# A change to a kernel

A Trainium2 kernel in raw Bass. Each change is traced through the code before it is run; then its result is given, and at the end why.

## The inputs

From the reference program:

~~~python
kernel_name = 'mk_adaln_ffn_d1_seqx_r4_f74301'
_drawn_inputs = setup_inputs
def setup_inputs(seed: int=0):
    np.random.seed(seed)
    _w = jnp.asarray
    def _rec_inputs():
        import jax
        import jax.numpy as jnp
        _rk = jax.random.key(seed)
        x = -1.394e-06 + 0.9999 * jax.random.normal(jax.random.fold_in(_rk, 1), (16, 256, 512), jnp.float32)
        _lenS = 256 - jax.random.randint(jax.random.fold_in(_rk, 7), (16,), 0, max(1, 256 // 4) + 1, jnp.int32)
        _lenS2 = 256 - jax.random.randint(jax.random.fold_in(_rk, 8), (16,), 0, max(1, 256 // 4) + 1, jnp.int32)
        cond_2048 = -0.00499425 + 1.0058 * jax.random.normal(jax.random.fold_in(_rk, 11), (16, 512), jnp.float32)
        return (x, cond_2048)
    x, cond_2048 = _rec_inputs()
    def _L0_cond_setup():
        import jax, jax.numpy as jnp
        import numpy as np
        B, T, D = (16, 128, 512)
        key = jax.random.key(seed)
        k0, k1, k2, k3 = jax.random.split(key, 4)
        scale = 1.0 / np.sqrt(D)
        return {'initial_state': jax.random.normal(k0, (B, D), jnp.float32), 'inputs': jax.random.normal(k1, (B, T, D), jnp.float32), 'W_ih': jax.random.normal(k2, (D, 3 * D), jnp.float32) * scale, 'W_hh': jax.random.normal(k3, (D, 3 * D), jnp.float32) * scale, 'b_ih': jnp.zeros((3 * D,), jnp.float32), 'b_hh': jnp.zeros((3 * D,), jnp.float32)}
    _L0_cond_all = _L0_cond_setup()
    _L0_cond_in = {k: v for k, v in _L0_cond_all.items() if k in ('W_ih', 'W_hh', 'b_ih', 'b_hh')}
    del _L0_cond_all
    def _L0_ffn_setup():
        import jax, jax.numpy as jnp
        import numpy as np
        IN_F, OUT_F = (512, 512)
        N_EXPERTS, RANK, TOP_K = (8, 128, 2)
        key = jax.random.key(seed)
        k_x, k_r, k_a, k_b = jax.random.split(key, 4)
        hidden_states = jax.random.normal(k_x, (4, 1024, IN_F), dtype=jnp.float32)
        router_w = jax.random.normal(k_r, (IN_F, N_EXPERTS), dtype=jnp.float32) * IN_F ** (-0.5)
        Wa = jax.random.normal(k_a, (N_EXPERTS, IN_F, RANK), dtype=jnp.float32) * IN_F ** (-0.5)
        Wb = jax.random.normal(k_b, (N_EXPERTS, RANK, OUT_F), dtype=jnp.float32) * RANK ** (-0.5)
        return {'hidden_states': hidden_states, 'router_w': router_w, 'Wa': Wa, 'Wb': Wb}
    _L0_ffn_all = _L0_ffn_setup()
    _L0_ffn_in = {k: v for k, v in _L0_ffn_all.items() if k in ('router_w', 'Wa', 'Wb')}
    del _L0_ffn_all
    return {'x': x, 'cond_2048': cond_2048, 'L0_cond_W_ih': _L0_cond_in['W_ih'], 'L0_cond_W_hh': _L0_cond_in['W_hh'], 'L0_cond_b_ih': _L0_cond_in['b_ih'], 'L0_cond_b_hh': _L0_cond_in['b_hh'], 'L0_ffn_router_w': _L0_ffn_in['router_w'], 'L0_ffn_Wa': _L0_ffn_in['Wa'], 'L0_ffn_Wb': _L0_ffn_in['Wb']}
def setup_inputs(seed=0):
    import zlib
    import numpy as np
    out = dict(_drawn_inputs(seed))
    spreads = {'L0_cond_b_ih': (0.0, 0.1), 'L0_cond_b_hh': (0.0, 0.1)}
    factors = {}
    for name, (base, spread) in spreads.items():
        noise = np.random.default_rng([zlib.crc32(name.encode()), seed]).standard_normal(out[name].shape)
        drawn = base * np.exp(spread * noise) if base else spread * noise
        out[name] = jnp.asarray(drawn.astype(out[name].dtype))
    for name, factor in factors.items():
        out[name] = (out[name] * factor).astype(out[name].dtype)
    return out
~~~

## The kernel

This version passes the check below. Parts that the changes do not touch are left out, as marked.

~~~python
from contextlib import ExitStack
import concourse.bass as bass
from concourse import mybir
F32 = mybir.dt.float32
F16 = mybir.dt.float16
BF16 = mybir.dt.bfloat16
U32 = mybir.dt.uint32
ALU = mybir.AluOpType
ACT = mybir.ActivationFunctionType
P = 128
PART_SCALE = 128.0
PROD_SCALE = PART_SCALE * PART_SCALE
TERMS = ((0, 0), (0, 1), (1, 0))
NORM_FLOOR = 1e-12
HN, RG, ZG = 0, 1, 2
def wait(eng, sem, value):
    if value > 0:
        eng.wait_ge(sem, value)
def gru_moe_kernel(nc, x, cond, W_ih, W_hh, b_ih, b_hh, router_w, Wa, Wb, out):
    B, T, D = x.shape
    NE, _, R = Wa.shape
    K = D // P
    S = P // B
    NB = T // S
    DOWN, SPLIT, UP, ADD = S + 1, S + 1, S + 4, S + 5
    YB = 6
    FIRST = 3
# ... lines 28 to 30 left out
    with ExitStack() as ctx:
        def sb(name, shape, dt=F32):
            return ctx.enter_context(nc.sbuf_tensor(name, shape, dt))
        def ps(name, shape):
            return ctx.enter_context(nc.psum_tensor(name, shape, F32))
        def sem(name):
            return ctx.enter_context(nc.semaphore(name))
# ... lines 38 to 61 left out
        XIN, XS = 5, 3
# ... lines 63 to 69 left out
        HB = 3
# ... lines 71 to 93 left out
        top_no = sb("top_no", [P, 8])
        gap = sb("gap", [P, 2])
        wt = sb("wt", [P, 2])
        wts = sb("wts", [P, 2])
        pick = sb("pick", [P, 2, NE])
        comb = sb("comb", [P, NE])
        y32 = sb("y32", [P, P])
        y = sb("y", [P, YB, 2, P], F16)
        acc = sb("acc", [P, D])
        outb = sb("outb", [P, D])
        gates = [ps(f"gates{i}", [P, 4 * P]) for i in range(2)]
        pairs = [ps(f"pairs{i}", [P, 4 * P]) for i in range(2)]
        ybanks = [ps(f"ybank{i}", [P, 4 * P]) for i in range(2)]
        obanks = [ps(f"obank{i}", [P, 4 * P]) for i in range(2)]
        LAST, LEFT = T - S, T - UP
        last_o = pairs + obanks + gates[0:1]
        first_banks = [obanks[0], ybanks[0], obanks[1]]
        def z_at(n):
            return gates[(n + 1) % 2][:, 2 * P:3 * P]
        def y_at(m):
            return ybanks[m % 2][:, 0:P]
        def router_at(f):
            return (ybanks[0] if f < NB - 1 else gates[1])[:, P:P + NE + 1]
        def o_at(m):
            return obanks[m % 2] if m < LEFT else last_o[(m - LEFT) % len(last_o)]
# ... lines 119 to 125 left out
        wih_loaded = [sem(f"wih{k}_loaded") for k in range(K)]
# ... lines 127 to 141 left out
        pair_done = sem("pair_done")
        primed = sem("primed")
        seeded = sem("seeded")
        gi_turned = sem("gi_turned")
        z_seeded = sem("z_seeded")
# ... lines 147 to 173 left out
        y32_ready = sem("y32_ready")
        ylo_ready = sem("ylo_ready")
# ... lines 176 to 180 left out
        N_CONST = 18
        def upper_half(part):
            return sqs[:, part, :].bitcast(BF16).rearrange("p (c h) -> p c h", h=2)[:, :, 1]
        SQ_STEPS, TOP_STEPS, RN_STEPS, COMB_STEPS = 4, 2, 2, 4
        SPLITS = []
# ... lines 186 to 197 left out
        N_IH_SPLITS = len(SPLITS)
        for k in range(K):
            split_hh(k)
        N_GRU_SPLITS = len(SPLITS)
        def half_of(half):
            return slice(half * NE // 2, (half + 1) * NE // 2)
        def split_wa(half):
            for k in range(K):
                src = wa32[k][:, half_of(half), :]
                parts = [wa[:, p, k, half_of(half), :] for p in range(2)]
                SPLITS.append((wa_loaded[half][k], 16, src, parts[0], [(src, parts[0], parts[1])]))
        def split_wb(e):
            src = wb32[:, e, :]
            SPLITS.append((wb_loaded[e], 16, src, wb[:, 0, e, :], [(src, wb[:, 0, e, :], wb[:, 1, e, :])]))
        SPLITS.append((rw_loaded, 16, rw32[:, :, :], rw[:, 0, :, :],
                       [(rw32[:, :, :], rw[:, 0, :, :], rw[:, 1, :, :])]))
        N_RW_SPLITS = len(SPLITS)
        wb_split_at, wa_split_at = {}, {}
        for half in range(2):
            split_wa(half)
            wa_split_at[half * NE // 2] = len(SPLITS)
        for e in range(NE):
            split_wb(e)
            wb_split_at[e] = len(SPLITS)
        def splits_before(n):
            return sum(len(SPLITS[i][4]) for i in range(n))
        X_AT = 5
        LEAD = 2
        def past(n):
            return n // S % HB
        block = ctx.enter_context(nc.Block())
        @block.sync
        def _(sp):
            def load_first(b):
                sp.dma_start(xin[:, b % XIN, :], x_blocks[b]).then_inc(first_loaded[b], 16)
            def load_x(b, half):
                wait(sp, acc_done, (b - XIN) * NE + 1)
                sp.dma_start(xin[half * P // 2:(half + 1) * P // 2, b % XIN, :],
                             x_blocks[b, half * S // 2:(half + 1) * S // 2]).then_inc(xin_loaded[b % 2], 16)
# ... lines 237 to 240 left out
            def store(f, half):
                sp.wait_ge(acc_done, (f + 1) * NE)
                sp.dma_start(out_blocks[f, half * S // 2:(half + 1) * S // 2], outb[half * P // 2:(half + 1) * P // 2, :]
                             ).then_inc(out_sent, 16)
            def load_hh(k):
                sp.dma_start(whh32[:, k, :, :, :].rearrange("p g j c -> p (g j c)"),
                             W_hh.rearrange("(p k) n -> k p n", k=K)[k]).then_inc(whh_loaded[k], 16)
            def load_late(i):
                if i < 2 * K:
                    half, k = i // K, i % K
                    if i == K // 2:
                        sp.wait_ge(weights_split, splits_before(N_GRU_SPLITS))
                    sp.dma_start(wa32[k][:, half_of(half), :], Wa[half_of(half)].rearrange("e (p k) r -> k p e r", k=K)[k]
                                 ).then_inc(wa_loaded[half][k], 16)
                else:
                    e = i - 2 * K
                    sp.dma_start(wb32[:, e, :], Wb[e]).then_inc(wb_loaded[e], 16)
            def beside(n):
                i, s = n // S, n % S
                sp.wait_ge(h_ready, n + 1)
                if LEAD + n < 2 * K + NE:
                    load_late(LEAD + n)
                if n in (1, 2):
                    load_x(FIRST, n - 1)
                if 1 <= i and i + 2 < NB:
                    b = i + 2
                    if s == 0:
                        sp.wait_ge(xhi_ready, b + 1)
                        wait(sp, pair_done, S // 2 * (b - XS + 1))
                        turn_x(b, 0, 0)
                    if s == 1:
                        turn_x(b, 0, 1)
                    if s == 2:
                        sp.wait_ge(xlo_begun, b + 1 - FIRST)
                        turn_x(b, 1, 0)
                    if s == 5:
                        sp.wait_ge(xlo_ready, b + 1)
                        turn_x(b, 1, 1)
                if 1 <= i and i + 3 < NB and s in (3, 4):
                    load_x(i + 3, s - 3)
                if 2 <= i and s in (6, 7):
                    store(i - 2, s - 6)
            sp.wait_ge(consts_ready, 2)
            groups = "(g j c) -> j g c"
            sp.dma_start(bias_h[0:P:32, HN, :], b_hh[2 * D:3 * D].rearrange("(j c) -> j c", j=K)).then_inc(bias_loaded, 16)
            sp.dma_start(bias_h[0:P:32, RG:ZG + 1, :], b_hh[0:2 * D].rearrange(groups, g=2, j=K)).then_inc(bias_loaded, 16)
            sp.dma_start(bias_i[0:P:32, :, :], b_ih.rearrange(groups, g=3, j=K)).then_inc(bias_loaded, 16)
            for j in range(K):
                sp.dma_start(cond_sb[32 * j:32 * j + B, :], cond[:, j * P:(j + 1) * P]).then_inc(cond_loaded, 16)
            for k in range(K):
                load_hh(k)
            sp.dma_start(rw32[:, :, :], router_w.rearrange("(p k) e -> p k e", k=K)).then_inc(rw_loaded, 16)
            for b in (1, 2):
                sp.wait_ge(whh_loaded[b], 16)
                load_first(b)
            sp.wait_ge(weights_split, splits_before(N_IH_SPLITS))
            for i in range(LEAD):
                load_late(i)
            for n in range(T):
                beside(n)
            for half in range(2):
                store(NB - 2, half)
            sp.wait_ge(acc_done, T)
            sp.dma_start(out_blocks[NB - 1, :, :, 0:D // 2], outb[:, 0:D // 2]).then_inc(out_sent, 16)
            sp.wait_ge(out_sent, 32 * (NB - 1) + 16)
            sp.wait_ge(last_half_sent, 16)
        @block.gpsimd
        def _(pool):
# ... lines 309 to 331 left out
            def split_x(b, half, n):
                of = slice(half * D // 2, (half + 1) * D // 2)
                pool.wait_ge(xhi_ready, b + 1)
                pool.wait_ge(x_scaled, b - 2)
                pool.wait_ge(both_parts_ready, 2 * (n + 2))
                low = nc.gpsimd.tensor_tensor(xh[:, b % 2, 1, of], x128[:, of], xh[:, b % 2, 0, of], ALU.subtract)
                low.then_inc(xlo_ready if half else xlo_begun, 1)
            def fold_squares(f, n):
                pool.wait_ge(sq_ready, f + 1)
                if n < T:
                    pool.wait_ge(both_parts_ready, 2 * (n + 2))
                nc.gpsimd.tensor_tensor(sq2[:, :], sq[:, 0:2 * P], sq[:, 2 * P:4 * P], ALU.add).then_inc(sq_step, 1)
            def add_squares(f, n):
                pool.wait_ge(sq_step, f * SQ_STEPS + 1)
                wait(pool, logits_done, f)
                if n < T:
                    pool.wait_ge(both_parts_ready, 2 * (n + 2))
                nc.gpsimd.tensor_tensor(sqs[:, 0, :], sq2[:, 0:P], sq2[:, P:2 * P], ALU.add).then_inc(sq_step, 1)
            def less_upper_half(f, part):
                pool.wait_ge(sq_step, f * SQ_STEPS + 2 + part)
                nc.gpsimd.tensor_tensor(sqs[:, part + 1, :], sqs[:, part, :], upper_half(part), ALU.subtract
                                        ).then_inc(sq_step, 1)
            def low_y(m):
                pool.wait_ge(yhi_ready, m + 1)
                pool.wait_ge(y32_ready, m + 1)
                wait(pool, o_done, m - YB + 1)
                nc.gpsimd.tensor_tensor(y[:, m % YB, 1, :], y32[:, :], y[:, m % YB, 0, :], ALU.subtract
                                        ).then_inc(ylo_ready, 1)
            def invert_norm(f):
                r0, most = f * RN_STEPS, NORM_FLOOR * PROD_SCALE
                pool.wait_ge(router_read, f + 1)
                nc.gpsimd.tensor_scalar(normf[:, :], router[:, NE:NE + 1], PROD_SCALE, most * most, ALU.mult, ALU.max
                                        ).then_inc(rnorm_step, 1)
                pool.wait_ge(rnorm_step, r0 + 1)
                wait(pool, wt_ready, f)
                nc.gpsimd.tensor_tensor(rnorm[:, :], normf[:, :], root_pow[:, :], ALU.pow).then_inc(rnorm_step, 1)
            def gaps(f):
                pool.wait_ge(top_step, f * TOP_STEPS + 1)
                wait(pool, wt_ready, f)
                nc.gpsimd.tensor_tensor(gap[:, 0:1], top[:, 0:1], top[:, 1:2], ALU.subtract).then_inc(gap_ready, 1)
                nc.gpsimd.tensor_tensor(gap[:, 1:2], top[:, 1:2], top[:, 0:1], ALU.subtract).then_inc(gap_ready, 1)
                pool.wait_ge(top_step, (f + 1) * TOP_STEPS)
                nc.gpsimd.tensor_copy(top_no[:, :], top_at[:, :]).then_inc(gap_ready, 1)
            def combine(f):
                c0 = f * COMB_STEPS
                pool.wait_ge(wt_ready, f + 1)
                nc.gpsimd.tensor_scalar(wts[:, :], wt[:, :], 1 / PROD_SCALE, None, ALU.mult).then_inc(comb_step, 1)
                pool.wait_ge(comb_step, c0 + 1)
                pool.wait_ge(gap_ready, 3 * (f + 1))
                for t in range(2):
                    nc.gpsimd.tensor_scalar(pick[:, t, :], expert_no[:, :], top_no[:, t:t + 1], wts[:, t:t + 1],
                                            ALU.is_equal, ALU.mult).then_inc(comb_step, 1)
                pool.wait_ge(comb_step, c0 + 3)
                wait(pool, acc_done, f * NE)
                nc.gpsimd.tensor_tensor(comb[:, :], pick[:, 0, :], pick[:, 1, :], ALU.add).then_inc(comb_step, 1)
# ... lines 387 to 394 left out
            def beside(n):
                i, s = n // S, n % S
                if s == 1 and 1 <= i:
                    fold_squares(i - 1, n)
                if s == 2 and 1 <= i:
                    add_squares(i - 1, n)
                    less_upper_half(i - 1, 0)
                if s == 3 and 1 <= i:
                    less_upper_half(i - 1, 1)
                if s in (0, 4) and 1 <= i and i + 2 < NB:
                    split_x(i + 2, s // 4, n)
                if 0 <= n - SPLIT:
                    low_y(n - SPLIT)
                if s == 3 and 1 <= i:
                    invert_norm(i - 1)
                    gaps(i - 1)
                if s == 4 and 1 <= i:
                    combine(i - 1)
            def last_experts():
                fold_squares(NB - 1, T)
                add_squares(NB - 1, T)
                for part in range(2):
                    less_upper_half(NB - 1, part)
                low_y(LAST - 1)
                for m in range(LAST, T):
                    low_y(m)
                    if m == LAST + 1:
                        invert_norm(NB - 1)
                        gaps(NB - 1)
                    if m == LAST + 2:
                        combine(NB - 1)
            for n in range(T):
                beside(n)
            last_experts()
        @block.scalar
        def _(act):
            for k in range(K):
                if k == 2:
                    act.dma_start(xin[:, 0, :], x_blocks[0]).then_inc(first_loaded[0], 16)
                act.dma_start(wih32[:, k, :, :].rearrange("p g n -> p (g n)"), W_ih[k * P:(k + 1) * P, :]
                              ).then_inc(wih_loaded[k], 16)
            def split_weights(n):
                loaded, count, src, hi, _ = SPLITS[n]
                act.wait_ge(loaded, count)
                nc.scalar.activation(hi, src, ACT.Copy, scale=PART_SCALE).then_inc(hi_split, 1)
            def split_first(b):
                act.wait_ge(first_turned, b + 1)
                nc.scalar.activation(xs[:, b, 0, :, :].rearrange("p k t -> p (k t)"), first_banks[b][:, :], ACT.Copy,
                                     scale=PART_SCALE).then_inc(xhi_ready, 1)
            def split_x(b):
                act.wait_ge(xin_loaded[b % 2], 32 * ((b - FIRST) // 2 + 1))
                wait(act, x_turned[b % 2], 64 * ((b - FIRST) // 2))
                nc.scalar.activation(xh[:, b % 2, 0, :], xin[:, b % XIN, :], ACT.Copy, scale=PART_SCALE
                                     ).then_inc(xhi_ready, 1)
            def scale_x(b):
                wait(act, xlo_ready, b)
                nc.scalar.activation(x128[:, :], xin[:, b % XIN, :], ACT.Copy, scale=PART_SCALE).then_inc(x_scaled, 1)
            def seed(n):
                q = n % 2
                act.wait_ge(pair_done, n // 2 + 1)
                wait(act, rh_turned, n - 1)
                wait(act, z_turned, n - 2)
                if n == 1:
                    act.wait_ge(z_turned, 1)
                if n == 1:
                    act.wait_ge(gi_turned, 2)
                elif n % 2:
                    act.wait_ge(gi_turned, n)
                nc.scalar.activation(gates[n % 2][:, 0:2 * P], pairs[n // 2 % 2][:, 0:2 * P], ACT.Copy,
                                     scale=step_rows[:, q:q + 1]).then_inc(seeded, 1)
            def seed_z(n):
                q = n % 2
                act.wait_ge(pair_done, n // 2 + 1)
                wait(act, rh_turned, n)
                wait(act, z_turned, n - 1)
                if n > 0:
                    act.wait_ge(gi_turned, n + 1)
                nc.scalar.activation(z_at(n), pairs[n // 2 % 2][:, 2 * P:3 * P], ACT.Copy,
                                     scale=step_rows[:, q:q + 1]).then_inc(z_seeded, 1)
            def keep_biases():
                act.wait_ge(bias_done, 1)
                nc.scalar.activation(bias_sums[:, :], pairs[1][:, P:4 * P], ACT.Copy).then_inc(bias_kept, 1)
            def put_biases(p):
                act.wait_ge(z_seeded, 2 * (p - 1))
                nc.scalar.activation(pairs[p % 2][:, P:4 * P], bias_sums[:, :], ACT.Copy).then_inc(bias_put, 1)
            def copy_high(n):
                act.wait_ge(hhi_ready, n + 2)
                nc.scalar.activation(hparts[:, past(n), :, n % S, 0:B], st[:, :, 0:B], ACT.Copy
                                     ).then_inc(both_parts_ready, 1)
            def gru_step(n):
                act.wait_ge(rh_summed, n + 1)
                nc.scalar.activation(rr[:, :], pre[:, RG, :, :].rearrange("p k b -> p (k b)"), ACT.Sigmoid,
                                     scale=1 / PROD_SCALE).then_inc(r_ready, 1)
                act.wait_ge(z_summed, n + 1)
                zpre = pre[:, ZG, :, :].rearrange("p k b -> p (k b)")
# ... lines 490 to 499 left out
            def square(f):
                wait(act, sq_step, (f - 1) * SQ_STEPS + 1)
                act.wait_ge(h_ready, (f + 1) * S + 1)
                nc.scalar.activation(sq[:, :], hist[:, f % HB, :, :, :].rearrange("p k s b -> p (k s b)"), ACT.Square
                                     ).then_inc(sq_ready, 1)
            def gather_states(f, part):
                act.wait_ge(both_parts_ready, 2 * ((f + 1) * S + 1))
                wait(act, logits_done, f)
                nc.scalar.activation(hf[:, part, :, :].rearrange("p k (s b) -> p (k s) b", b=B),
                                     hparts[:, f % HB, :, :, part * B:(part + 1) * B].rearrange(
                                         "p k s b -> p (k s) b"), ACT.Copy).then_inc(hf_ready, 1)
            def read_router(f):
                act.wait_ge(logits_done, f + 1)
                wait(act, top_step, f * TOP_STEPS)
                wait(act, rnorm_step, f * RN_STEPS)
                nc.scalar.activation(router[:, :], router_at(f), ACT.Copy).then_inc(router_read, 1)
            def weigh(f):
                act.wait_ge(rnorm_step, (f + 1) * RN_STEPS)
                act.wait_ge(gap_ready, 3 * f + 2)
                wait(act, comb_step, f * COMB_STEPS)
                nc.scalar.activation(wt[:, :], gap[:, :], ACT.Sigmoid, scale=rnorm[:, :]).then_inc(wt_ready, 1)
            def split_y(m):
                act.wait_ge(y_done, m + 1)
                wait(act, o_done, m - YB + 1)
                nc.scalar.activation(y[:, m % YB, 0, :], y_at(m), ACT.Copy, scale=1 / PART_SCALE
                                     ).then_inc(yhi_ready, 1)
                wait(act, ylo_ready, m)
                nc.scalar.activation(y32[:, :], y_at(m), ACT.Copy, scale=1 / PART_SCALE).then_inc(y32_ready, 1)
            def beside(n):
                i, s = n // S, n % S
                if n + 2 < T:
                    seed(n + 2)
                if s == 3 and 1 <= i:
                    read_router(i - 1)
                if 0 <= n - SPLIT:
                    split_y(n - SPLIT)
                if s % 2 == 0 and n + 4 < T:
                    put_biases(n // 2 + 2)
                if s == 0 and 1 <= i:
                    square(i - 1)
                if s in (1, 2) and 1 <= i:
                    gather_states(i - 1, s - 1)
                if s == 4 and 1 <= i:
                    weigh(i - 1)
                if s == X_AT and i + 3 < NB:
                    split_x(i + 3)
                if s == X_AT + 2 and i + 3 < NB:
                    scale_x(i + 3)
                if n < FIRST - 1:
                    split_first(n + 1)
                if 0 <= n < len(SPLITS) - N_GRU_SPLITS:
                    split_weights(N_GRU_SPLITS + n)
            def last_experts():
                square(NB - 1)
                for part in range(2):
                    gather_states(NB - 1, part)
                split_y(LAST - 1)
                for m in range(LAST, T):
                    split_y(m)
                    if m == LAST + 1:
                        read_router(NB - 1)
                    if m == LAST + 2:
                        weigh(NB - 1)
                act.wait_ge(last_half_done, 1)
                act.dma_start(out_blocks[NB - 1, :, :, D // 2:D], outb[:, D // 2:D]).then_inc(last_half_sent, 16)
            act.wait_ge(consts_ready, 4)
            nc.scalar.activation(table_use[:, :], ones[:, :], ACT.Sigmoid)
# ... lines 567 to 583 left out
        def _(dve):
            def split_first(b):
                hi, lo = [xs[:, b, part, :, :].rearrange("p k t -> p (k t)") for part in range(2)]
                dve.wait_ge(xhi_ready, b + 1)
                nc.vector.scalar_tensor_tensor(out=lo, in0=first_banks[b][:, :], scalar=PART_SCALE, in1=hi,
                                               op0=ALU.mult, op1=ALU.subtract).then_inc(xlo_ready, 1)
            def split_weights(n):
                dve.wait_ge(hi_split, n + 1)
                for src, hi, lo in SPLITS[n][4]:
                    nc.vector.scalar_tensor_tensor(out=lo, in0=src, scalar=PART_SCALE, in1=hi, op0=ALU.mult,
                                                   op1=ALU.subtract).then_inc(weights_split, 1)
            def high_low(n):
                dve.wait_ge(h_ready, n + 2)
                nc.vector.tensor_tensor(hparts[:, past(n), :, n % S, B:2 * B], hist[:, past(n), :, n % S, :],
                                        st[:, :, 0:B], ALU.subtract).then_inc(both_parts_ready, 1)
            def turn_state():
                dve.wait_ge(cond_loaded, 16 * K)
                nc.vector.transpose(cond_t[:, :, :], cond_sb[:, :].rearrange("p (c k) -> p k c", k=K)
                                    ).then_inc(cond_turned, 1)
            def turn_gi(p, half):
                dve.wait_ge(seeded, 2 * p + half + 1 if p else 1)
                if p == 0:
                    dve.wait_ge(z_seeded, 1)
                ks = slice(half * K // 2, (half + 1) * K // 2)
                nc.vector.transpose(gi_n[:, p % 2, ks, :], pairs[p % 2][:, 3 * P:4 * P].rearrange(
                    "p (c k) -> p k c", k=K)[:, ks, :]).then_inc(gi_turned, 1)
            def low_state():
                dve.wait_ge(hhi_ready, 1)
                high_low(-1)
            def gru_step(n):
                g = gates[n % 2]
                dve.wait_ge(rh_done, n + 1)
                nc.vector.transpose(tr[:, 0:2 * K, :].rearrange("p (g k) c -> p g k c", k=K),
                                    g[:, 0:2 * P].rearrange("p (g c k) -> p g k c", g=2, k=K)).then_inc(rh_turned, 1)
                dve.wait_ge(rh_turned, n + 1)
                nc.vector.tensor_tensor(pre[:, 0:2, :, :].rearrange("p g k b -> p (g k) b"), tr[:, 0:2 * K, 0:B],
                                        tr[:, 0:2 * K, B:2 * B], ALU.add).then_inc(rh_summed, 1)
                dve.wait_ge(z_done, n + 1)
                nc.vector.transpose(tr[:, 2 * K:3 * K, :], z_at(n).rearrange("p (c k) -> p k c", k=K)
                                    ).then_inc(z_turned, 1)
                dve.wait_ge(z_turned, n + 1)
                nc.vector.tensor_tensor(pre[:, ZG, :, :], tr[:, 2 * K:3 * K, 0:B], tr[:, 2 * K:3 * K, B:2 * B],
                                        ALU.add).then_inc(z_summed, 1)
                dve.wait_ge(r_ready, n + 1)
                nc.vector.tensor_tensor(rhn[:, :, :].rearrange("p k b -> p (k b)"), rr[:, :],
                                        pre[:, HN, :, :].rearrange("p k b -> p (k b)"), ALU.mult).then_inc(rhn_ready, 1)
                dve.wait_ge(gi_turned, 2 * (n // 2 + 1))
                dve.wait_ge(rhn_ready, n + 1)
                nc.vector.tensor_tensor(npre[:, :, :], rhn[:, :, :], gi_n[:, n // 2 % 2, :, n % 2 * B:(n % 2 + 1) * B],
                                        ALU.add).then_inc(npre_ready, 1)
                dve.wait_ge(z_ready, n + 1)
                nc.vector.tensor_tensor(v[:, :, :], zz[:, :, :], hist[:, past(n - 1), :, (n - 1) % S, :], ALU.mult)
                dve.wait_ge(n_ready, n + 1)
                nc.vector.scalar_tensor_tensor(out=u[:, :], in0=nn[:, :], scalar=PART_SCALE, in1=omz[:, :],
                                               op0=ALU.mult, op1=ALU.mult).then_inc(u_ready, 1)
                dve.wait_ge(u_ready, n + 1)
                uu = u[:, :].rearrange("p (k b) -> p k b", b=B)
                nc.vector.tensor_tensor(st[:, :, 0:B], uu, v[:, :, :], ALU.add).then_inc(hhi_ready, 1)
                nc.vector.tensor_tensor(hist[:, past(n), :, n % S, :], uu, v[:, :, :], ALU.add).then_inc(h_ready, 1)
                high_low(n)
            def rank_experts(f):
                dve.wait_ge(router_read, f + 1)
                wait(dve, gap_ready, 3 * f)
                nc.vector.max(top[:, :], router[:, 0:NE]).then_inc(top_step, 1)
                dve.wait_ge(top_step, f * TOP_STEPS + 1)
                nc.vector.max_index(top_at[:, :], top[:, :], router[:, 0:NE]).then_inc(top_step, 1)
            def add_expert(m):
                f, e = m // NE, m % NE
                dve.wait_ge(o_done, m + 1)
                if e == 0:
                    dve.wait_ge(comb_step, (f + 1) * COMB_STEPS)
                if e == NE - 1:
                    wait(dve, out_sent, 32 * f)
                wait(dve, acc_done, m)
                if m == T - 1:
                    for n0 in (0, D // 2):
                        of = slice(n0, n0 + D // 2)
                        nc.vector.scalar_tensor_tensor(out=outb[:, of], in0=o_at(m)[:, of], scalar=comb[:, e:e + 1],
                                                       in1=acc[:, of], op0=ALU.mult, op1=ALU.add
                                                       ).then_inc(last_half_done if n0 else acc_done, 1)
                    return
                nc.vector.scalar_tensor_tensor(out=(outb if e == NE - 1 else acc)[:, :], in0=o_at(m)[:, :],
                                               scalar=comb[:, e:e + 1],
                                               in1=(xin[:, f % XIN, :] if e == 0 else acc[:, :]),
                                               op0=ALU.mult, op1=ALU.add).then_inc(acc_done, 1)
            def beside(n):
                i, s = n // S, n % S
                if 0 <= n - ADD < T:
                    add_expert(n - ADD)
                if n + 2 < T:
                    turn_gi(n // 2 + 1, n % 2)
                if s == 3 and 1 <= i <= NB:
                    rank_experts(i - 1)
                if n < FIRST - 1:
                    split_first(n + 1)
                if 0 <= n - 1 < len(SPLITS) - N_GRU_SPLITS:
                    split_weights(N_GRU_SPLITS + n - 1)
            def last_experts():
                for m in range(T - ADD, T):
                    add_expert(m)
                    if m == LEFT + 3:
                        rank_experts(NB - 1)
            for n in range(N_GRU_SPLITS):
                split_weights(n)
                if n == 8:
                    split_first(0)
                if n == 8:
# ... lines 691 to 700 left out
        def _(pe):
            def turned(b, k, part):
                return xs[:, b % XS, part, k, :]
            def turn_first(b):
                pe.wait_ge(first_loaded[b], 16)
                for k in range(K):
                    mm = nc.tensor.transpose(first_banks[b][:, k * P:(k + 1) * P], xin[:, b, k * P:(k + 1) * P],
                                             ident[:, :])
                mm.then_inc(first_turned, 1)
# ... lines 710 to 714 left out
            def pair_part(p, ks):
                bank, b, t0 = pairs[p % 2], 2 * p // S, 2 * p % S * B
                if 0 in ks:
                    if p == 1:
                        pe.wait_ge(bias_kept, 1)
                    wait(pe, bias_put, p - 1)
                    wait_turned(b)
                for k in ks:
                    for ph, pw in TERMS:
                        for j in range(K):
                            mm = nc.tensor.matmul(bank[32 * j:32 * j + 32, P:4 * P], turned(b, k, ph)[:, t0:t0 + 2 * B],
                                                  wx[:, pw, k, j, :], start=False, stop=(k == K - 1),
                                                  skip_group_check=True)
                if K - 1 in ks:
                    mm.then_inc(pair_done, 1)
# ... lines 730 to 741 left out
            def first_part(k):
                pe.wait_ge(weights_split, splits_before(3 * (k + 1)))
                pair_part(0, (k,))
            def first_state_part():
                prior = hparts[:, past(-1), :, S - 1, :]
                pe.wait_ge(seeded, 1)
                pe.wait_ge(z_seeded, 1)
                pe.wait_ge(both_parts_ready, 2)
                sides = ((gates[0][:, 0:2 * P], slice(0, 2 * P), rh_done), (z_at(0), slice(2 * P, 3 * P), z_done))
                for pw in range(2):
                    for k in range(K):
                        if pw == 0:
                            pe.wait_ge(hi_split, N_IH_SPLITS + 3 * (k + 1))
                        else:
                            pe.wait_ge(weights_split, splits_before(N_IH_SPLITS + 3 * (k + 1)))
                        for bank, cols, done in sides:
                            for j in range(K):
                                mm = nc.tensor.matmul(bank[32 * j:32 * j + 32, :],
                                                      (st if pw else prior)[:, k, :], whh[:, pw, k, j, cols],
                                                      start=False, stop=(pw == 1 and k == K - 1), skip_group_check=True)
                            if pw == 1 and k == K - 1:
                                mm.then_inc(done, 1)
# ... lines 764 to 790 left out
            def route(f):
                if f == 0:
                    pe.wait_ge(weights_split, splits_before(N_RW_SPLITS))
                if f == NB - 1:
                    pe.wait_ge(rh_turned, T)
                    pe.wait_ge(z_turned, T)
                wait(pe, router_read, f)
                pe.wait_ge(sq_step, (f + 1) * SQ_STEPS)
                for part in range(3):
                    nc.tensor.matmul(router_at(f)[:, NE:NE + 1], upper_half(part), ones_bf[:, :],
                                     start=(part == 0), stop=(part == 2), skip_group_check=True)
                pe.wait_ge(hf_ready, 2 * (f + 1))
                n = 0
                for k in range(K):
                    for ph, pw in TERMS:
                        mm = nc.tensor.matmul(router_at(f)[:, 0:NE], hf[:, ph, k, :], rw[:, pw, k, :], start=(n == 0),
                                              stop=(n == 3 * K - 1), skip_group_check=True)
                        n += 1
                mm.then_inc(logits_done, 1)
            def expert_down(m):
                f, e = m // NE, m % NE
                wait(pe, yhi_ready, m - 1)
                wait(pe, y32_ready, m - 1)
                if m % 2 == 0 and e >= NE // 2 and m < LAST:
                    pe.wait_ge(router_read, f + 1)
                if e == 0:
                    pe.wait_ge(both_parts_ready, 2 * ((f + 1) * S + 1))
                if m in wa_split_at:
                    pe.wait_ge(weights_split, splits_before(wa_split_at[m]))
                n = 0
                for k in range(K):
                    for ph, pw in TERMS:
                        mm = nc.tensor.matmul(y_at(m), wa[:, pw, k, e, :],
                                              hparts[:, f % HB, k, :, ph * B:(ph + 1) * B],
                                              start=(n == 0), stop=(n == 3 * K - 1), skip_group_check=True)
                        n += 1
                mm.then_inc(y_done, 1)
            def up_term(m, term, tiles):
                ph, pw = TERMS[term]
                rows = P // tiles
                for j in range(tiles):
                    mm = nc.tensor.matmul(o_at(m)[rows * j:rows * j + rows, :], y[:, m % YB, ph, rows * j:rows * j + rows],
                                          wb[:, pw, m % NE, :], start=(term == 0), stop=(term == 2),
                                          skip_group_check=True)
                if term == 2:
                    mm.then_inc(o_done, 1)
            def up_ready(m):
                pe.wait_ge(ylo_ready, m + 1)
                wait(pe, acc_done, m - 1)
                if m in wb_split_at:
                    pe.wait_ge(weights_split, splits_before(wb_split_at[m]))
            def last_up(m):
                pe.wait_ge(ylo_ready, m + 1)
                if o_at(m) in obanks and m < LEFT + len(last_o):
                    pe.wait_ge(acc_done, LEFT)
                elif o_at(m) in pairs and m < LEFT + len(last_o):
                    pe.wait_ge(seeded, T)
                    pe.wait_ge(z_seeded, T)
                    pe.wait_ge(gi_turned, T)
                elif o_at(m) in gates and m < LEFT + len(last_o):
                    pe.wait_ge(rh_turned, T)
                    pe.wait_ge(z_turned, T)
                else:
                    pe.wait_ge(acc_done, m - len(last_o) + 1)
                for term in range(3):
                    up_term(m, term, 1)
            def beside_odd(n):
                i, s = n // S, n % S
                if 0 <= n - ADD:
                    up_term(n - ADD, 2, 1)
                if 0 <= n - DOWN:
                    expert_down(n - DOWN)
                if s == 3 and 1 <= i:
                    route(i - 1)
                if 0 <= n - DOWN:
                    expert_down(n - DOWN + 1)
                if 0 <= n - UP:
                    up_ready(n - UP)
                    for term in range(3):
                        up_term(n - UP, term, 1)
                if n == 1:
                    turn_first(2)
            def beside_even(n):
                if n == 0:
                    pair_part(1, (2, 3))
                    turn_first(1)
                elif n + 2 < T:
                    pair_part(n // 2 + 1, range(K))
                if 0 <= n - UP:
                    up_ready(n - UP)
                    for term in range(2):
                        up_term(n - UP, term, K)
            def last_experts():
                last_up(LEFT)
                last_up(LEFT + 1)
                for m in range(LAST, T):
                    expert_down(m)
                    last_up(m + LEFT + 2 - LAST)
                    if m == LAST + 1:
                        route(NB - 1)
                for m in range(T + LEFT + 2 - LAST, T):
                    last_up(m)
            pe.wait_ge(consts_ready, N_CONST)
            zeros = st[:, :, :].rearrange("p k c -> p (k c)")
            for g in gates:
                for c in range(3):
                    mm = nc.tensor.matmul(g[:, c * P:(c + 1) * P], zeros, zeros, start=(c == 0), stop=(c == 2),
# ... lines 898 to 900 left out
            turn_first(0)
            put_first_biases()
            wait_turned(0)
            for k in range(K):
                first_part(k)
            pair_part(1, (0, 1))
            first_state_part()
            beside_even(0)
            for n in range(1, T):
                state_part(n)
                if n % 2:
                    beside_odd(n)
                else:
                    beside_even(n)
            last_experts()
_INS = ['x', 'cond_2048', 'L0_cond_W_ih', 'L0_cond_W_hh', 'L0_cond_b_ih', 'L0_cond_b_hh', 'L0_ffn_router_w',
        'L0_ffn_Wa', 'L0_ffn_Wb']
def kernel(**inputs):
# ... lines 919 to 923 left out
    for name in _INS:
        a = np.ascontiguousarray(inputs[name])
        arrays[f"in_{name}"] = a
        args.append(nc.dram_tensor(f"in_{name}", a.shape, mybir.dt.from_np(a.dtype), kind="ExternalInput").ap())
    shape = inputs['x'].shape
    args.append(nc.dram_tensor("out_0", shape, F32, kind="ExternalOutput").ap())
# ... lines 930 to 932 left out
~~~

## The check

Each version is built for the chip and then run in the instruction-level simulator with its race detector on. The run must end, and the outputs must be finite and agree with the reference within bounds. A version can fail by a data race, a semaphore race, a deadlock, NaN or inf, wrong values, a read of memory that it has not written, or a refusal by the build. The simulator fills memory that was never written with NaN and refuses most reads of bytes that still belong to an earlier tile.

## Change 1, to the kernel above

~~~diff
--- before.py
+++ after.py
@@ -97,7 +97,7 @@
         wts = sb("wts", [P, 2])
         pick = sb("pick", [P, 2, NE])
         comb = sb("comb", [P, NE])
-        y32 = sb("y32", [P, P])
+        y32 = sb("y32", [P, 2, P])
         y = sb("y", [P, YB, 2, P], F16)
         acc = sb("acc", [P, D])
         outb = sb("outb", [P, D])
@@ -105,7 +105,7 @@
         pairs = [ps(f"pairs{i}", [P, 4 * P]) for i in range(2)]
         ybanks = [ps(f"ybank{i}", [P, 4 * P]) for i in range(2)]
         obanks = [ps(f"obank{i}", [P, 4 * P]) for i in range(2)]
-        LAST, LEFT = T - S, T - UP
+        LAST, LEFT = T - S, T - UP - 1
         last_o = pairs + obanks + gates[0:1]
         first_banks = [obanks[0], ybanks[0], obanks[1]]
         def z_at(n):
@@ -209,16 +209,25 @@
         def split_wb(e):
             src = wb32[:, e, :]
             SPLITS.append((wb_loaded[e], 16, src, wb[:, 0, e, :], [(src, wb[:, 0, e, :], wb[:, 1, e, :])]))
+        wb_split_at, wa_split_at = {}, {}
+        split_wa(0)
+        wa_split_at[0] = len(SPLITS)
         SPLITS.append((rw_loaded, 16, rw32[:, :, :], rw[:, 0, :, :],
                        [(rw32[:, :, :], rw[:, 0, :, :], rw[:, 1, :, :])]))
         N_RW_SPLITS = len(SPLITS)
-        wb_split_at, wa_split_at = {}, {}
-        for half in range(2):
-            split_wa(half)
-            wa_split_at[half * NE // 2] = len(SPLITS)
-        for e in range(NE):
+        split_wb(0)
+        wb_split_at[0] = len(SPLITS)
+        split_wa(1)
+        wa_split_at[NE // 2] = len(SPLITS)
+        for e in range(1, NE):
             split_wb(e)
             wb_split_at[e] = len(SPLITS)
+        FIRST_AT = {1: 0, 2: 5}
+        LATE_AT, at = {}, N_GRU_SPLITS
+        for n in range(T):
+            if n not in FIRST_AT.values() and at < len(SPLITS):
+                LATE_AT[n] = range(at, at + (2 if at == N_RW_SPLITS - 1 else 1))
+                at = LATE_AT[n].stop
         def splits_before(n):
             return sum(len(SPLITS[i][4]) for i in range(n))
         X_AT = 5
@@ -245,15 +254,16 @@
             def load_hh(k):
                 sp.dma_start(whh32[:, k, :, :, :].rearrange("p g j c -> p (g j c)"),
                              W_hh.rearrange("(p k) n -> k p n", k=K)[k]).then_inc(whh_loaded[k], 16)
+            late = [(0, k) for k in range(K)] + [0] + [(1, k) for k in range(K)] + list(range(1, NE))
             def load_late(i):
-                if i < 2 * K:
-                    half, k = i // K, i % K
+                if isinstance(late[i], tuple):
+                    half, k = late[i]
                     if i == K // 2:
                         sp.wait_ge(weights_split, splits_before(N_GRU_SPLITS))
                     sp.dma_start(wa32[k][:, half_of(half), :], Wa[half_of(half)].rearrange("e (p k) r -> k p e r", k=K)[k]
                                  ).then_inc(wa_loaded[half][k], 16)
                 else:
-                    e = i - 2 * K
+                    e = late[i]
                     sp.dma_start(wb32[:, e, :], Wb[e]).then_inc(wb_loaded[e], 16)
             def beside(n):
                 i, s = n // S, n % S
@@ -287,6 +297,7 @@
             sp.dma_start(bias_i[0:P:32, :, :], b_ih.rearrange(groups, g=3, j=K)).then_inc(bias_loaded, 16)
             for j in range(K):
                 sp.dma_start(cond_sb[32 * j:32 * j + B, :], cond[:, j * P:(j + 1) * P]).then_inc(cond_loaded, 16)
+            sp.wait_ge(wih_loaded[K // 2], 16)
             for k in range(K):
                 load_hh(k)
             sp.dma_start(rw32[:, :, :], router_w.rearrange("(p k) e -> p k e", k=K)).then_inc(rw_loaded, 16)
@@ -355,7 +366,7 @@
                 pool.wait_ge(yhi_ready, m + 1)
                 pool.wait_ge(y32_ready, m + 1)
                 wait(pool, o_done, m - YB + 1)
-                nc.gpsimd.tensor_tensor(y[:, m % YB, 1, :], y32[:, :], y[:, m % YB, 0, :], ALU.subtract
+                nc.gpsimd.tensor_tensor(y[:, m % YB, 1, :], y32[:, m % 2, :], y[:, m % YB, 0, :], ALU.subtract
                                         ).then_inc(ylo_ready, 1)
             def invert_norm(f):
                 r0, most = f * RN_STEPS, NORM_FLOOR * PROD_SCALE
@@ -412,17 +423,17 @@
                     combine(i - 1)
             def last_experts():
                 fold_squares(NB - 1, T)
+                low_y(LAST - 1)
                 add_squares(NB - 1, T)
                 for part in range(2):
                     less_upper_half(NB - 1, part)
-                low_y(LAST - 1)
-                for m in range(LAST, T):
+                low_y(LAST)
+                low_y(LAST + 1)
+                invert_norm(NB - 1)
+                gaps(NB - 1)
+                combine(NB - 1)
+                for m in range(LAST + 2, T):
                     low_y(m)
-                    if m == LAST + 1:
-                        invert_norm(NB - 1)
-                        gaps(NB - 1)
-                    if m == LAST + 2:
-                        combine(NB - 1)
             for n in range(T):
                 beside(n)
             last_experts()
@@ -456,10 +467,8 @@
                 wait(act, z_turned, n - 2)
                 if n == 1:
                     act.wait_ge(z_turned, 1)
-                if n == 1:
-                    act.wait_ge(gi_turned, 2)
-                elif n % 2:
-                    act.wait_ge(gi_turned, n)
+                if n > 0:
+                    act.wait_ge(gi_turned, max(n + 1, 2))
                 nc.scalar.activation(gates[n % 2][:, 0:2 * P], pairs[n // 2 % 2][:, 0:2 * P], ACT.Copy,
                                      scale=step_rows[:, q:q + 1]).then_inc(seeded, 1)
             def seed_z(n):
@@ -467,8 +476,6 @@
                 act.wait_ge(pair_done, n // 2 + 1)
                 wait(act, rh_turned, n)
                 wait(act, z_turned, n - 1)
-                if n > 0:
-                    act.wait_ge(gi_turned, n + 1)
                 nc.scalar.activation(z_at(n), pairs[n // 2 % 2][:, 2 * P:3 * P], ACT.Copy,
                                      scale=step_rows[:, q:q + 1]).then_inc(z_seeded, 1)
             def keep_biases():
@@ -523,8 +530,8 @@
                 wait(act, o_done, m - YB + 1)
                 nc.scalar.activation(y[:, m % YB, 0, :], y_at(m), ACT.Copy, scale=1 / PART_SCALE
                                      ).then_inc(yhi_ready, 1)
-                wait(act, ylo_ready, m)
-                nc.scalar.activation(y32[:, :], y_at(m), ACT.Copy, scale=1 / PART_SCALE).then_inc(y32_ready, 1)
+                wait(act, ylo_ready, m - 1)
+                nc.scalar.activation(y32[:, m % 2, :], y_at(m), ACT.Copy, scale=1 / PART_SCALE).then_inc(y32_ready, 1)
             def beside(n):
                 i, s = n // S, n % S
                 if n + 2 < T:
@@ -545,15 +552,16 @@
                     split_x(i + 3)
                 if s == X_AT + 2 and i + 3 < NB:
                     scale_x(i + 3)
-                if n < FIRST - 1:
-                    split_first(n + 1)
-                if 0 <= n < len(SPLITS) - N_GRU_SPLITS:
-                    split_weights(N_GRU_SPLITS + n)
+                for b in range(1, FIRST):
+                    if n == FIRST_AT[b]:
+                        split_first(b)
+                for k in LATE_AT.get(n, ()):
+                    split_weights(k)
             def last_experts():
                 square(NB - 1)
+                split_y(LAST - 1)
                 for part in range(2):
                     gather_states(NB - 1, part)
-                split_y(LAST - 1)
                 for m in range(LAST, T):
                     split_y(m)
                     if m == LAST + 1:
@@ -601,9 +609,12 @@
                 nc.vector.transpose(cond_t[:, :, :], cond_sb[:, :].rearrange("p (c k) -> p k c", k=K)
                                     ).then_inc(cond_turned, 1)
             def turn_gi(p, half):
-                dve.wait_ge(seeded, 2 * p + half + 1 if p else 1)
+                dve.wait_ge(pair_done, p + 1)
                 if p == 0:
+                    dve.wait_ge(seeded, 1)
                     dve.wait_ge(z_seeded, 1)
+                elif half:
+                    dve.wait_ge(z_seeded, 2 * p + 1)
                 ks = slice(half * K // 2, (half + 1) * K // 2)
                 nc.vector.transpose(gi_n[:, p % 2, ks, :], pairs[p % 2][:, 3 * P:4 * P].rearrange(
                     "p (c k) -> p k c", k=K)[:, ks, :]).then_inc(gi_turned, 1)
@@ -640,6 +651,8 @@
                 uu = u[:, :].rearrange("p (k b) -> p k b", b=B)
                 nc.vector.tensor_tensor(st[:, :, 0:B], uu, v[:, :, :], ALU.add).then_inc(hhi_ready, 1)
                 nc.vector.tensor_tensor(hist[:, past(n), :, n % S, :], uu, v[:, :, :], ALU.add).then_inc(h_ready, 1)
+                if n + 2 < T:
+                    turn_gi(n // 2 + 1, n % 2)
                 high_low(n)
             def rank_experts(f):
                 dve.wait_ge(router_read, f + 1)
@@ -670,18 +683,17 @@
                 i, s = n // S, n % S
                 if 0 <= n - ADD < T:
                     add_expert(n - ADD)
-                if n + 2 < T:
-                    turn_gi(n // 2 + 1, n % 2)
                 if s == 3 and 1 <= i <= NB:
                     rank_experts(i - 1)
-                if n < FIRST - 1:
-                    split_first(n + 1)
-                if 0 <= n - 1 < len(SPLITS) - N_GRU_SPLITS:
-                    split_weights(N_GRU_SPLITS + n - 1)
+                for b in range(1, FIRST):
+                    if n == FIRST_AT[b] + 1:
+                        split_first(b)
+                for k in LATE_AT.get(n - 1, ()):
+                    split_weights(k)
             def last_experts():
                 for m in range(T - ADD, T):
                     add_expert(m)
-                    if m == LEFT + 3:
+                    if m == LAST - 1:
                         rank_experts(NB - 1)
             for n in range(N_GRU_SPLITS):
                 split_weights(n)
@@ -844,9 +856,10 @@
                 if o_at(m) in obanks and m < LEFT + len(last_o):
                     pe.wait_ge(acc_done, LEFT)
                 elif o_at(m) in pairs and m < LEFT + len(last_o):
-                    pe.wait_ge(seeded, T)
-                    pe.wait_ge(z_seeded, T)
-                    pe.wait_ge(gi_turned, T)
+                    steps = T - 2 if m == LEFT else T
+                    pe.wait_ge(seeded, steps)
+                    pe.wait_ge(z_seeded, steps)
+                    pe.wait_ge(gi_turned, steps)
                 elif o_at(m) in gates and m < LEFT + len(last_o):
                     pe.wait_ge(rh_turned, T)
                     pe.wait_ge(z_turned, T)
@@ -856,7 +869,7 @@
                     up_term(m, term, 1)
             def beside_odd(n):
                 i, s = n // S, n % S
-                if 0 <= n - ADD:
+                if 0 <= n - ADD and n < T - 1:
                     up_term(n - ADD, 2, 1)
                 if 0 <= n - DOWN:
                     expert_down(n - DOWN)
@@ -864,31 +877,33 @@
                     route(i - 1)
                 if 0 <= n - DOWN:
                     expert_down(n - DOWN + 1)
-                if 0 <= n - UP:
+                if 0 <= n - UP < LEFT:
                     up_ready(n - UP)
                     for term in range(3):
                         up_term(n - UP, term, 1)
-                if n == 1:
+                if n == 3:
                     turn_first(2)
             def beside_even(n):
                 if n == 0:
                     pair_part(1, (2, 3))
-                    turn_first(1)
                 elif n + 2 < T:
                     pair_part(n // 2 + 1, range(K))
                 if 0 <= n - UP:
                     up_ready(n - UP)
                     for term in range(2):
                         up_term(n - UP, term, K)
+                if n == T - 2:
+                    up_term(n - UP, 2, K)
+                    last_up(LEFT)
             def last_experts():
-                last_up(LEFT)
                 last_up(LEFT + 1)
+                last_up(LEFT + 2)
                 for m in range(LAST, T):
                     expert_down(m)
-                    last_up(m + LEFT + 2 - LAST)
-                    if m == LAST + 1:
+                    if m == LAST + 2:
                         route(NB - 1)
-                for m in range(T + LEFT + 2 - LAST, T):
+                    last_up(m + LEFT + 3 - LAST)
+                for m in range(T + LEFT + 3 - LAST, T):
                     last_up(m)
             pe.wait_ge(consts_ready, N_CONST)
             zeros = st[:, :, :].rearrange("p k c -> p (k c)")
@@ -904,6 +919,7 @@
             for k in range(K):
                 first_part(k)
             pair_part(1, (0, 1))
+            turn_first(1)
             first_state_part()
             beside_even(0)
             for n in range(1, T):
~~~

### Trace

1. The hunks in order:
- `y32` becomes `[P, 2, P]`; `LEFT` goes from 244 to 243 (T=256, UP=12).
- The split list is reordered: wa half 0, rw, wb0, wa half 1, wb1..7. `FIRST_AT` and `LATE_AT` are new.
- The SP list `late` is new, and SP waits on `wih_loaded[2]` before the hh loads.
- Pool: `low_y` indexes y32 by m%2, and its tail is reordered.
- Act: the gi_turned waits in `seed` and `seed_z` change, `split_y` waits on ylo m-1, the first and late splits move, and the tail is reordered.
- DVE: `turn_gi` has new waits and moves inside `gru_step`. Splits and `rank_experts` are re-indexed.
- PE: `last_up(LEFT)` waits on T-2, the odd and even tails change, route comes later, and turn_first(1) and (2) move.

2. Split numbering. PE waits give 12 ih splits (3 per k) and 12 hh splits, so N_GRU_SPLITS=24. wa0 takes 24..27 (wa_split_at[0]=28), rw is 28 (N_RW_SPLITS=29), wb0 is 29, wa1 takes 30..33 (wa_split_at[4]=34), and wb1..7 take 34..40. LATE_AT: n=1..4 gives 24..27, n=6 gives 28 and 29, n=7..10 gives 30..33, and n=11..17 gives 34..40. Act runs them at n and DVE at n+1, in the same order, so `hi_split, n + 1` matches.

3. Do the weights arrive before PE needs them? expert_down(0) at n=9 waits for 28 (DVE step 5). route(0) at n=11 waits for 29 (DVE step 7). expert_down(4) at n=13 waits for 34 (DVE step 11). Up e at n=12+e has its split at DVE 11+e. Load i is issued at SP step i-2: wb0 at 2 (used at 6), wa1 at 3..6 (used at 7..10), wb1 at 7 (used at 11). No cycle arises.

4. Could an earlier load overwrite storage still in use? The wait at `i == K // 2` still precedes every load from i=2 on, and i=0,1 are unchanged. Declarations of wa32 and wb32 are left out, so any other sharing cannot be judged. The SP wait on `wih_loaded[K // 2]` depends only on DMAs that Act issues unconditionally at its start, so it ends.

5. The late split_first(2). Act at n=5 first runs `split_x(3)` (s == X_AT), then `split_first(2)`. So xhi_ready reaches 3 by split_x(3) and 4 by split_first(2). DVE's split_first(2) waits for `xhi_ready, b + 1` = 3. Can DVE read xs[2] high before it is written? DVE runs it in beside(6), after gru_step(6), which waited for `r_ready` 7. Act produces that in gru_step(6), behind beside(5). The Trainium skill's PSUM page calls the ScalarE queue strict FIFO and says engine-attached updates fire on completion, so r_ready 7 follows split_first(2). The kernel already relies on such cover: the `v` multiply has no increment and is covered by `u_ready`. All xhi increments come from Act, so no different engines race. SP and Pool wait for 4 on block 3, which needs both increments. Closed.

6. xlo_ready comes from two engines: DVE's third is at step 6, and Pool's first is split_x(3) half 1 at n=12 after `both_parts_ready` 28, which follows DVE step 6. Act's scale_x(3) at n=7 waits for 3, supplied at DVE step 6. No cycle.

7. First banks. turn_first(1) writes ybanks[0] and DVE finishes with it at step 1; expert_down(0) at n=9 waits for 28 splits, from DVE step 5. turn_first(2) at n=3 writes obanks[1] and DVE finishes at step 6; up(1) at n=13 waits for 35 splits, from DVE step 12. Block 1 is used by pair 4 at PE n=6 and block 2 by pair 8 at n=14, later than both splits. `wait_turned` is left out.

8. turn_gi against Act's reads of the same pairs bank. For pair p, half 0 runs in DVE gru_step(2p-2) after pair_done p+1. seed(2p) waits for gi_turned 2p+1, which is that turn. Half 1 in gru_step(2p-1) waits for z_seeded 2p+1, hence after seed_z(2p) and, by FIFO, seed(2p). seed(2p+1) waits for gi_turned 2p+2. With p=1: seed(2) needs 3, half 1 needs z_seeded 3, seed(3) needs 4.

9. Is the wait removed from seed_z missed? `wait(act, rh_turned, n)` needs DVE's first transpose of gru_step(n-1), while the turn for n sits in gru_step(n-2), earlier on DVE. For n=1, DVE's printed gru_step holds no turn for p=0 though it waits for gi_turned 2, so both were issued before it; rh_turned 1 covers them. put_biases(p+2) waits for z_seeded 2p+2, after seed(2p+1) and so after both turns. Closed.

10. Deadlock through the moved turn? DVE gru_step(2p-2) now waits for pair_done p+1 before high_low. PE's pair_part(p) follows state_part(2p-2) and needs bias_put p-1, made at Act step 2p-4. It does not need the state held back. Half 1 needs seed_z(2p); its call lies in left-out lines, but its waits (rh_turned 2p, z_turned 2p-1) and put_biases' z_seeded count place it in Act gru_step(2p-1). h_ready and hhi_ready are raised before turn_gi, so copy_high is not held. gi_n slot (p+1)%2 was last read on DVE for pair p-1. npre still finds both halves.

11. y32: Act writes slot m%2 after ylo_ready m-1, meaning low_y(m-2) is finished with that slot. low_y(m) waits for y32_ready m+1. The ring is sound.

12. PE end. At n=254 PE runs terms 0,1 then 2 of 242, all with K row slices, then last_up(243). n=255 skips both. Afterwards come 244, 245, then m=248..255 gives 246..253, then 254, 255. Each is covered once. For 243 the bank is pairs[0]; its last user is pair 126 (steps 252, 253), so counts of 254 suffice. The last put_biases is p=127 at n=250, on pairs[1]. 244 waits for T. 245 and 246 wait for acc_done 243. 247 is gates[0] after rh_turned and z_turned T. From 248, `m - len(last_o) + 1` frees the bank five earlier.

13. Is last_up(243) inside step 254 a cycle? It needs ylo_ready 244: expert_down(243) at PE 251, split_y(243) at Act 252, low_y(243) at Pool 252. gi_turned 254 comes from DVE 251. All are earlier.

14. Tail cycle test. Pool: fold_squares, low_y(247), the other squares, low_y(248), low_y(249), norm, gaps, combine, low_y(250). PE: downs 248..250 interleaved with ups 246 and 247, then route. expert_down(250) needs only split_y(248). read_router follows split_y(249), which needs ylo 248. Up 247 precedes route, so add_expert(247) and then rank_experts (247 = LAST-1) proceed. split_y(250) needs ylo 249, given before combine; weigh follows, then combine. up(250) needs low_y(250), after combine; up(253) needs acc_done 249, from add_expert(248) after comb_step 128. This chain ends.

15. Route writes gates[1] after both T counts while up 247 uses gates[0], so no bank clash. y32 grows 512 bytes per partition; the total cannot be formed here.

16. The riskiest access is DVE's split_first(2), whose own wait is too low after the reorder; the earlier `dve.wait_ge(r_ready, n + 1)` with n=6 closes it. The pairs-bank ordering is closed by `gi_turned` and `z_seeded`. No fault was found, so the forecast is a pass, with residual doubt on unprinted storage sharing.

Verdict before the run: it passes the check (chance of passing: 82 in 100).

### Result

The version passed the check.

## Why change 1 passed

A near version deadlocked:

~~~text
DeadlockException: Deadlock detected!
simulate(): machine quiescent with 47 timeline(s) still parked — deadlock:
  core 0 I-10282: parked on SemWait { wait: SyncWait { sync_type: semaphore, id: 158, ant_name: Some("r_ready"), wait_mode: sem_ge_imm, wait_value: Some(9), wait_reg: None }, receive_overhead_ns: 7 }
  core 0 I-18316: parked on SemWait { wait: SyncWait { sync_type: semaphore, id: 164, ant_name: Some("hhi_ready"), wait_mode: sem_ge_imm, wait_value: Some(10), wait_reg: None }, receive_overhead_ns: 29 }
~~~

From that version to this one:

~~~diff
--- before.py
+++ after.py
@@ -223,5 +223,5 @@
             split_wb(e)
             wb_split_at[e] = len(SPLITS)
-        FIRST_AT = {1: 0, 2: 11}
+        FIRST_AT = {1: 0, 2: 5}
         LATE_AT, at = {}, N_GRU_SPLITS
         for n in range(T):
@@ -870,5 +870,5 @@
             def beside_odd(n):
                 i, s = n // S, n % S
-                if 0 <= n - ADD:
+                if 0 <= n - ADD and n < T - 1:
                     up_term(n - ADD, 2, 1)
                 if 0 <= n - DOWN:
@@ -882,5 +882,5 @@
                     for term in range(3):
                         up_term(n - UP, term, 1)
-                if n == 9:
+                if n == 3:
                     turn_first(2)
             def beside_even(n):
@@ -894,4 +894,5 @@
                         up_term(n - UP, term, K)
                 if n == T - 2:
+                    up_term(n - UP, 2, K)
                     last_up(LEFT)
             def last_experts():
~~~

The easiest place to break is block 2's late first split. Act's `scale_x(3)` runs at step 7, because `X_AT + 2` is 7, and its `wait(act, xlo_ready, b)` asks for 3. `split_first` on DVE must supply the third increment, since Pool's first comes only at n=12. With `FIRST_AT = {1: 0, 2: 5}`, DVE runs `split_first(2)` under `if n == FIRST_AT[b] + 1:`, in step 6. That step needs nothing from Act's `beside(7)`. `if n == 3:` puts `turn_first(2)` before Act's step 5 needs `first_turned` 3.

The near version had 11 and 9. DVE's third `xlo_ready` was then due only in step 12, which the run never reached, while Act stopped in step 7. Act had finished its step 7 sigmoid, so `r_ready` stood at 8. I-10282, waiting for `r_ready` 9, fits DVE's `gru_step(8)`. I-18316, waiting for `hhi_ready` 10, is likely PE's step 9, whose lines are left out. Neither printed wait names `xlo_ready`, so Act's place in the cycle is derived from the code. The rule is the code's own: a count must be supplied by work that does not stand behind its waiter.

On a chip. No chip run of this version is shown, and a pass in the simulator leaves that open.

The trace in hindsight. The forecast was right. Step 6 decided it: `xlo_ready` 3 at DVE step 6, needed by Act at step 7. Step 3's "Up e at n=12+e has its split at DVE 11+e" fails for e=0: split 29 runs at DVE step 7, still before n=12. Step 10's "gi_n slot (p+1)%2 was last read on DVE for pair p-1" checks the wrong slot: `turn_gi(p, ...)` writes p%2, last read for pair p-2, finished earlier on DVE. Step 16 ranks the low `xhi_ready` wait first; the near run's fault is step 6's. Steps 5 and 10 rest partly on left-out Act lines. The pass settles, in the simulator, the doubt about unprinted storage sharing.

To carry over. When a change delays the work that raises a shared counter, find every wait on that count by step number, and check that the engine supplying it can reach that work without the waiting engine passing its own wait.
